# Ring recycling and row indices of the three edge aggregations: the Pool queue takes over the slot waits, the SP relay becomes a row counter plus a final refill

A Trainium2 kernel in raw Bass, reviewed for correctness before it was run.

## The reference

~~~python
import numpy as np
import jax
import jax.numpy as jnp
def _softmax(x, axis=-1):
    return jax.nn.softmax(x, axis=axis)
def _gelu(x):
    return jax.nn.gelu(x, approximate=True)
def _silu(x):
    return jax.nn.silu(x)
def _sigmoid(x):
    return jax.nn.sigmoid(x)
def _layernorm(x, axis=-1, eps=1e-05):
    m = jnp.mean(x, axis=axis, keepdims=True)
    v = jnp.var(x, axis=axis, keepdims=True)
    return (x - m) / jnp.sqrt(v + eps)
def _scatter_add(tgt, idx, src, axis=0):
    return tgt.at[idx].add(src)
def _segment_sum(src, seg, n):
    return jax.ops.segment_sum(src, seg, n)
kernel_name = 'mk_gnn_preln_d2_gnn_r8_27dfb2'
def setup_inputs(seed: int=0):
    np.random.seed(seed)
    _w = jnp.asarray
    def _rec_inputs():
        import jax
        import jax.numpy as jnp
        _gk = jax.random.key(seed)
        x = -0.0002117 + 1 * jax.random.normal(jax.random.fold_in(_gk, 1), (6250, 512), jnp.float32)
        src = jax.random.randint(jax.random.fold_in(_gk, 2), (100000,), 0, 6250, jnp.int32)
        dst = jnp.minimum((6250 * jax.random.uniform(jax.random.fold_in(_gk, 3), (100000,)) ** 2.0).astype(jnp.int32), 49999)
        _o = jnp.argsort(dst, stable=True)
        src = src[_o]
        dst = dst[_o]
        return (x, src, dst)
    x, src, dst = _rec_inputs()
    def _L0_gnn_setup():
        import jax, jax.numpy as jnp
        import numpy as np
        N = 6250
        E = 50000
        IN_FEATS = 512
        HEADS = 8
        OUT_FEATS = 64
        NEG_SLOPE = 0.2
        key = jax.random.key(seed)
        ks = jax.random.split(key, 12)
        HF = HEADS * OUT_FEATS
        s = 1.0 / np.sqrt(IN_FEATS)
        inp = {'feat': jax.random.normal(ks[0], (N, IN_FEATS), dtype=jnp.float32), 'src': jax.random.randint(ks[1], (E,), 0, N, dtype=jnp.int32), 'dst': jax.random.randint(ks[2], (E,), 0, N, dtype=jnp.int32), 'W_src': jax.random.normal(ks[3], (IN_FEATS, HF), dtype=jnp.float32) * s, 'b_src': jax.random.normal(ks[4], (HF,), dtype=jnp.float32) * 0.01, 'W_dst': jax.random.normal(ks[5], (IN_FEATS, HF), dtype=jnp.float32) * s, 'b_dst': jax.random.normal(ks[6], (HF,), dtype=jnp.float32) * 0.01, 'W_val': jax.random.normal(ks[7], (IN_FEATS, HF), dtype=jnp.float32) * s, 'b_val': jax.random.normal(ks[8], (HF,), dtype=jnp.float32) * 0.01, 'attn_l': jax.random.normal(ks[9], (HEADS, OUT_FEATS), dtype=jnp.float32) * 0.1, 'attn_r': jax.random.normal(ks[10], (HEADS, OUT_FEATS), dtype=jnp.float32) * 0.1}
        return inp
    _L0_gnn_all = _L0_gnn_setup()
    _L0_gnn_in = {k: v for k, v in _L0_gnn_all.items() if k in ('W_src', 'b_src', 'W_dst', 'b_dst', 'W_val', 'b_val', 'attn_l', 'attn_r')}
    del _L0_gnn_all
    def _L1_gnn_setup():
        import jax, jax.numpy as jnp
        import numpy as np
        N_NODES = 6250
        N_EDGES = 50000
        D = 512
        SELF_LOOP_W = 2.0
        def _gcn_layer(x, W, b, src, dst, n_nodes):
            h = x @ W
            ones = jnp.ones(src.shape[0], dtype=h.dtype)
            deg = jax.ops.segment_sum(ones, dst, num_segments=n_nodes) + SELF_LOOP_W
            dinv = jnp.where(deg > 0, jax.lax.rsqrt(deg), 0.0)
            norm = dinv[src] * dinv[dst]
            msgs = h[src] * norm[:, None]
            agg = jax.ops.segment_sum(msgs, dst, num_segments=n_nodes)
            agg = agg + h * (SELF_LOOP_W * dinv * dinv)[:, None]
            return agg + b
        key = jax.random.key(seed)
        k0, k1, k2, k3 = jax.random.split(key, 4)
        t_rep = jax.random.normal(k0, (N_NODES, D), dtype=jnp.float32)
        edge_index = jax.random.randint(k1, (2, N_EDGES), 0, N_NODES, dtype=jnp.int64)
        W1 = jax.random.normal(k2, (D, D), dtype=jnp.float32) / np.sqrt(D).astype(np.float32)
        b1 = jnp.zeros((D,), jnp.float32)
        W2 = jax.random.normal(k3, (D, D), dtype=jnp.float32) / np.sqrt(D).astype(np.float32)
        b2 = jnp.zeros((D,), jnp.float32)
        return {'t_rep': t_rep, 'edge_index': edge_index, 'W1': W1, 'b1': b1, 'W2': W2, 'b2': b2}
    _L1_gnn_all = _L1_gnn_setup()
    _L1_gnn_in = {k: v for k, v in _L1_gnn_all.items() if k in ('W1', 'b1', 'W2', 'b2')}
    del _L1_gnn_all
    return {'x': x, 'src': src, 'dst': dst, 'L0_gnn_W_src': _L0_gnn_in['W_src'], 'L0_gnn_b_src': _L0_gnn_in['b_src'], 'L0_gnn_W_dst': _L0_gnn_in['W_dst'], 'L0_gnn_b_dst': _L0_gnn_in['b_dst'], 'L0_gnn_W_val': _L0_gnn_in['W_val'], 'L0_gnn_b_val': _L0_gnn_in['b_val'], 'L0_gnn_attn_l': _L0_gnn_in['attn_l'], 'L0_gnn_attn_r': _L0_gnn_in['attn_r'], 'L1_gnn_W1': _L1_gnn_in['W1'], 'L1_gnn_b1': _L1_gnn_in['b1'], 'L1_gnn_W2': _L1_gnn_in['W2'], 'L1_gnn_b2': _L1_gnn_in['b2']}
def reference(x, src, dst, L0_gnn_W_src, L0_gnn_b_src, L0_gnn_W_dst, L0_gnn_b_dst, L0_gnn_W_val, L0_gnn_b_val, L0_gnn_attn_l, L0_gnn_attn_r, L1_gnn_W1, L1_gnn_b1, L1_gnn_W2, L1_gnn_b2):
    import jax
    import jax.numpy as jnp
    def _L0_gnn_ref(feat, src, dst, W_src, b_src, W_dst, b_dst, W_val, b_val, attn_l, attn_r):
        import jax, jax.numpy as jnp
        import numpy as np
        N = 6250
        E = 50000
        IN_FEATS = 512
        HEADS = 8
        OUT_FEATS = 64
        NEG_SLOPE = 0.2
        feat_src = (feat @ W_src + b_src).reshape(N, HEADS, OUT_FEATS)
        feat_dst = (feat @ W_dst + b_dst).reshape(N, HEADS, OUT_FEATS)
        feat_v = (feat @ W_val + b_val).reshape(N, HEADS, OUT_FEATS)
        el = jnp.einsum('nhf,hf->nh', feat_src, attn_l)
        er = jnp.einsum('nhf,hf->nh', feat_dst, attn_r)
        e = el[src] + er[dst]
        e = jnp.where(e >= 0, e, NEG_SLOPE * e)
        e_max = jax.ops.segment_max(e, dst, num_segments=N)
        e_max = jnp.where(jnp.isfinite(e_max), e_max, 0.0)
        exp_e = jnp.exp(e - e_max[dst])
        denom = jax.ops.segment_sum(exp_e, dst, num_segments=N)
        a = exp_e / jnp.maximum(denom[dst], 1e-16)
        msg = feat_v[src] * a[:, :, None]
        rst = jax.ops.segment_sum(msg, dst, num_segments=N)
        return rst.reshape(N, HEADS * OUT_FEATS)
    def _L1_gnn_ref(t_rep, edge_index, W1, b1, W2, b2):
        import jax, jax.numpy as jnp
        import numpy as np
        N_NODES = 6250
        N_EDGES = 50000
        D = 512
        SELF_LOOP_W = 2.0
        def _gcn_layer(x, W, b, src, dst, n_nodes):
            h = x @ W
            ones = jnp.ones(src.shape[0], dtype=h.dtype)
            deg = jax.ops.segment_sum(ones, dst, num_segments=n_nodes) + SELF_LOOP_W
            dinv = jnp.where(deg > 0, jax.lax.rsqrt(deg), 0.0)
            norm = dinv[src] * dinv[dst]
            msgs = h[src] * norm[:, None]
            agg = jax.ops.segment_sum(msgs, dst, num_segments=n_nodes)
            agg = agg + h * (SELF_LOOP_W * dinv * dinv)[:, None]
            return agg + b
        src, dst = (edge_index[0], edge_index[1])
        x = _gcn_layer(t_rep, W1, b1, src, dst, N_NODES)
        x = jax.nn.relu(x)
        x = _gcn_layer(x, W2, b2, src, dst, N_NODES)
        x = jax.nn.relu(x)
        return x
    edge_index = jnp.stack([src, dst])
    h = jnp.maximum(_layernorm(x, axis=-1), 0.0)
    x = x + _L0_gnn_ref(h, src, dst, L0_gnn_W_src, L0_gnn_b_src, L0_gnn_W_dst, L0_gnn_b_dst, L0_gnn_W_val, L0_gnn_b_val, L0_gnn_attn_l, L0_gnn_attn_r)
    h = jnp.maximum(_layernorm(x, axis=-1), 0.0)
    x = x + _L1_gnn_ref(h, edge_index, L1_gnn_W1, L1_gnn_b1, L1_gnn_W2, L1_gnn_b2)
    return x
_drawn_inputs = setup_inputs
def setup_inputs(seed=0):
    import zlib
    import numpy as np
    out = dict(_drawn_inputs(seed))
    spreads = {'L1_gnn_b1': (0.0, 0.1), 'L1_gnn_b2': (0.0, 0.1)}
    factors = {'L0_gnn_b_src': 8.0,
     'L0_gnn_W_dst': 2.978,
     'L0_gnn_b_dst': 8.0,
     'L0_gnn_b_val': 6.481,
     'L0_gnn_attn_r': 2.827}
    for name, (base, spread) in spreads.items():
        noise = np.random.default_rng([zlib.crc32(name.encode()), seed]).standard_normal(out[name].shape)
        drawn = base * np.exp(spread * noise) if base else spread * noise
        out[name] = jnp.asarray(drawn.astype(out[name].dtype))
    for name, factor in factors.items():
        out[name] = (out[name] * factor).astype(out[name].dtype)
    return out
~~~

## The kernel before

This version passed the check below.

Parts that the change does not touch are left out, as marked.

~~~python
import numpy as np
import concourse.bass as bass
from concourse import mybir
from contextlib import ExitStack
F32 = mybir.dt.float32
BF16 = mybir.dt.bfloat16
F16 = mybir.dt.float16
I32 = mybir.dt.int32
ALU = mybir.AluOpType
ACT = mybir.ActivationFunctionType
AX = mybir.AxisListType
ds = bass.ds
P = 128
N, E, D, H = 6250, 100000, 512, 8
F = D // H
KC = D // P
TILES = -(-N // P)
NP = TILES * P
LAST = N - (TILES - 1) * P
J = -(-E // P)
EP = J * P
SLOTS = 8
BANKS = 4
AW = D + H
# ... lines 25 to 33 left out
CUT = Cut(2)
CHUNK_BLOCKS = -(-J // P)
UNITS = J // 2
RING = (6, 8)
SIXTH = -(-2 ** 16 // 6)
GE = CUT.edges
GROUPS = CUT.groups
SP = CUT.steps
XL = 8
OS = 8
EARLY_X1 = 20
LATE_X1 = 16
IDX = 24
PER_IDX = IDX // 2
GPAD = -(-J // IDX) * IDX
LAG = 2
OFFS = 8
WORD = 1023
MSGS = 3
PAIRS = 3
WB = 12
ROW = 391
ROWS = EP // ROW
SEEK = 7
HALF = 24
XACT = 3
AHEAD = 8
GCOLS = 18
PCOLS = J - GCOLS
PB = -(-PCOLS // P)
Q = 4
ZW = 184
KT = 4
NA = -(-TILES // KT)
EARLY = GCOLS
V1 = 9
V_AT = (V1 + 18, V1 + 25)
EXP_AT = (V1 + 31, V1 + 32)
W_AT = (V1 + 36, V1 + 37, V1 + 37, V1 + 38, V1 + 39, V1 + 39, TILES, TILES)
HT = 4
ER_LOAD = 104
RDEN = 8
XR = 4
SHORT = 3
BIG = 1e38
EPS = 1e-5
SLOPE = 0.2
class Step:
    def __init__(self, k, j, count, inner, turn=None):
        self.k, self.j, self.count, self.inner, self.turn = k, j, count, inner, turn
    def live(self, lag=0):
        return self.inner or 0 <= self.k - lag < self.count
    def past(self, n, lag=0):
        return self.inner or self.k - lag >= n
def pipelined(eng, count, unroll, lag, body, tail=0):
    lo = -(-(lag + unroll) // unroll) * unroll
    hi = lo + (count - tail - lo) // unroll * unroll
# ... lines 91 to 98 left out
def build(nc, x, src, dst, W_src, b_src, W_dst, b_dst, W_val, b_val, attn_l, attn_r, W1, b1, W2, b2, out):
    ctx = ExitStack()
    with ctx:
        def sb(name, shape, dt=F32):
            return ctx.enter_context(nc.sbuf_tensor(name, shape, dt))
        def ps(name, shape):
            return ctx.enter_context(nc.psum_tensor(name, shape, F32))
        def sem(name):
            return ctx.enter_context(nc.semaphore(name))
        def dram(name, shape, dt=F32):
            return nc.dram_tensor(name, shape, dt, kind="Internal").ap()
# ... lines 110 to 146 left out
        x1_stats = sb("x1_stats", [P, 2, 6])
        mv = sb("mv", [P, 2, 2])
        std = sb("std", [P, 2])
        rstd = sb("rstd", [P, 2])
        nmr = sb("nmr", [P, 2])
        epsc = sb("epsc", [P, 1])
        twoc = sb("twoc", [P, 1])
        eler_hots = sb("eler_hots", [P, TILES * 2 * H])
        src_flat = sb("src_flat", [P, SP + SP // 2 + SP], I32)
        need_i = sb("need_i", [P, CUT.blocks], I32)
        slotcol_i = [sb(f"slotcol_i_{name}", [P, CUT.blocks], I32) for name in ("gat", "gcn")]
        ends_row = sb("ends_row", [1, UNITS + 1], I32)
        src_group = sb("src_group", [P, GPAD], I32)
        ndrel = sb("ndrel", [P, 2 * SP])
        slot_i = sb("slot_i", [1, 8 + CUT.blocks * P], I32)
        hist = sb("hist", [P, TILES])
        dinv = sb("dinv", [P, TILES])
        ind = sb("ind", [P, TILES])
        small = sb("small", [P, 8, TILES])
        er_idx = sb("er_idx", [P, TILES], I32)
        zeros = sb("zeros", [P, ZW])[:, :]
        row_idx = sb("row_idx", [P, 2, IDX], I32)
        need_row = src_flat[0:1, 0:SP // 2]
        slot_row = [src_flat[0:1, SP // 2 + n * SP:SP // 2 + (n + 1) * SP] for n in range(2)]
        edgecols_i = sb("edgecols_i", [P, 2], I32)
        edgecols = sb("edgecols", [P, 2])
        stepcols = sb("stepcols", [P, 6, CUT.blocks])
        tail_st = sb("tail_st", [P, 2, H])
        carry = sb("carry", [P, H])
        el = edge[:, 0:J * H].rearrange("p (j h) -> p j h", h=H)
        top = edge[:, J * H:2 * J * H].rearrange("p (j h) -> p j h", h=H)
        w_step = edge[:, 0:SP * 2 * H].rearrange("p (w q) -> p w q", q=2 * H)
        w_rows = edge[:, SP * 2 * H:SP * 2 * H + 2 * GE * H].rearrange("p (b n) -> p b n", b=2)
        msgs = edge[:, SP * 2 * H:SP * 2 * H + MSGS * 2 * AW].rearrange("p (m c n) -> p m c n", m=MSGS, n=AW)
# ... lines 181 to 207 left out
        class Region:
            def __init__(self, ap):
                self.ap, self.at = ap, 0
            def __call__(self, n):
# ... lines 212 to 290 left out
        er_scattered = [sem("er_scattered0"), sem("er_scattered1")]
        w_in = [sem(f"w_in{k}") for k in range(CUT.blocks)]
        dve_prep, pe_prep, er_idx_set, w_exp = map(sem, ("dve_prep", "pe_prep", "er_idx_set", "w_exp"))
        lasts_in, counted, elerT_set, eler_turned = map(sem, ("lasts_in", "counted", "elerT_set", "eler_turned"))
        seek_in = [sem("seek_in0"), sem("seek_in1")]
        w_turned, w_placed, big_zeroed = map(sem, ("w_turned", "w_placed", "big_zeroed"))
        low_kept, src_hot_set, el_summed, a_hot_set, el_masked, el_picked = map(sem, (
            "low_kept", "src_hot_set", "el_summed", "a_hot_set", "el_masked", "el_picked"))
        low_in = [sem(f"low_in{b}") for b in range(4)]
        ht_kept, low_before = low_in, [16 * len(range(n, TILES, HT)) for n in range(HT)]
        gcn_rows_in = [sem(f"gcn_rows_in{u}") for u in range(RING[1])]
        gat_rows_in = [sem(f"gat_rows_in{u}") for u in range(RING[0])]
        idx_in = [sem("idx_in0"), sem("idx_in1")]
        batches = [len(range(b * PER_IDX, UNITS, 2 * PER_IDX)) for b in range(2)]
        agg = []
        for n, (name, c) in enumerate((("gat", 0), ("gcn1", 1), ("gcn2", 1))):
            units = RING[c]
            agg.append(dict(
                weighted=c == 0, units=units, freed=1 + c,
                rows_in=(gat_rows_in, gcn_rows_in)[c], idx_before=[16 * n * batches[b] for b in range(2)],
                rows_before=[32 * (n == 2) * len(range(u, UNITS, units)) for u in range(units)],
                rows_ready=sem(f"{name}_rows_ready"), slot_free=sem(f"{name}_slot_free"),
                dist_set=sem(f"{name}_dist_set"), onehot_set=sem(f"{name}_onehot_set"),
                step_sum=sem(f"{name}_step_sum"), acc_added=sem(f"{name}_acc_added")))
        xb_set, w_ps_set, msg_set = sem("xb_set"), sem("w_ps_set"), sem("msg_set")
        rden_set, xr_scaled, x1_set, x1_stat, x1_var, x1_std, x1_rstd, x1_nmr = map(sem, (
            "rden_set", "xr_scaled", "x1_set", "x1_stat", "x1_var", "x1_std", "x1_rstd", "x1_nmr"))
        xr_in, xr_before = low_in, [low_before[n] + 16 * len(range(n, PCOLS // Q, XR)) for n in range(XR)]
        x1_kept = [sem("x1_kept0"), sem("x1_kept1")]
        mids = []
        for n in ("gcn1", "gcn2"):
            mids.append(dict(
                w_in=sem(f"{n}_w_in"), y_set=sem(f"{n}_y_set"), h_set=sem(f"{n}_h_set"), turned=sem(f"{n}_turned"),
                hT_set=sem(f"{n}_hT_set"), summed=sem(f"{n}_summed"), tab_set=sem(f"{n}_tab_set"),
# ... lines 325 to 344 left out
        def wait_alone(name, eng, which, value):
            eng.wait_ge(which, value)
            eng.sem_inc(waits_passed[name], 1)
        def on_all(vec):
            return vec.rearrange("(a n) -> a n", a=1).broadcast_to([P, D])
# ... lines 350 to 353 left out
        def _(dve):
            def did(ins):
                prep[0] += 1
                ins.then_inc(dve_prep, 1)
                dve.wait_ge(dve_prep, prep[0])
            def issue(ins):
                prep[0] += 1
                ins.then_inc(dve_prep, 1)
            def settle():
                dve.wait_ge(dve_prep, prep[0])
            def turned():
                pe_steps[0] += 1
# ... lines 366 to 633 left out
                    if b == 0:
                        dve.wait_ge(stepdst_in, 16 * CUT.blocks)
                    for k in range(2):
                        issue(dve.tensor_scalar(b_f[:, i % 2, k * GE:(k + 1) * GE], dst_i_of[:, b + k, :],
                                                tile0[:, b + k:b + k + 1], -1.0, ALU.subtract, ALU.mult))
                else:
                    if b == 0:
                        dve.wait_ge(chunks_in, 32)
                    n = min(4, CHUNK_BLOCKS - b) * P
                    issue(dve.tensor_copy(b_f[:, i % 2, 0:n], src_i_of[:, b * P:b * P + n]))
                marks[f"block{i}"] = prep[0]
            dve.wait_ge(ends_kept, 16)
            issue(dve.memset(src_group[:, J:GPAD], 0))
            to_turn(0)
            for i, (side, b) in enumerate(turns):
                if i + 1 < len(turns):
                    to_turn(i + 1)
                turned()
                if side == "dst":
                    got = tr[i % 2][:, :].rearrange("p (b c w) -> p b w c", b=2, c=2)
                    for k in range(2):
                        n_w = min(P, SP - (b + k) * P)
                        at = slice((b + k) * P * 2, ((b + k) * P + n_w) * 2)
                        issue(dve.tensor_copy(ndrel[:, at].rearrange("p (w c) -> p w c", c=2), got[:, k, 0:n_w, :]))
                else:
# ... lines 659 to 695 left out
            def aggregate_weighted(a):
                offs, need, slot = [None], [None], [None]
                def step(s):
                    if s.j % OFFS == 0:
                        if s.live():
# ... lines 701 to 708 left out
                    if s.live():
                        weights = w_ps[s.j // WB][:, s.j % WB, :].rearrange("p (c h) -> p c h", c=2)
                        if s.j % WB == 0:
                            dve.wait_ge(w_ps_set, s.turn * 2 + (s.j // WB + 1))
                        if s.j % 2 == 0:
                            dve.wait_ge(a["rows_ready"], need[0][s.j % OFFS // 2] & WORD)
                        got = rows_wmat[:, ds(slot[0][s.j % OFFS], 2 * AW)].rearrange("p (c n) -> p c n", c=2)
                        dve.tensor_tensor(msgs[:, s.j % MSGS, :, 0:D].rearrange("p c (h f) -> p c h f", f=F),
                                          got[:, :, 0:D].rearrange("p c (h f) -> p c h f", f=F),
                                          weights.unsqueeze(3).to_broadcast([P, 2, H, F]), ALU.mult).then_inc(msg_set, 1)
                    if s.live(LAG):
                        w, bank = s.k - LAG, (s.j - LAG) % PAIRS
                        dve.wait_ge(a["step_sum"], w + 1)
                        if s.past(1, LAG):
                            dve.wait_ge(a["acc_added"], 2 * w)
# ... lines 724 to 728 left out
            def aggregate(a):
                offs = [None]
                def step(s):
                    if s.j % OFFS == 0:
                        offs[0] = load_offs(s.k)
                    if s.live(LAG):
                        w, bank = s.k - LAG, (s.j - LAG) % BANKS
                        dve.wait_ge(a["step_sum"], w + 1)
                        if s.past(1, LAG):
                            dve.wait_ge(a["acc_added"], w)
                        o = offs[0][s.j % OFFS]
                        dve.tensor_tensor(big[:, ds(o, D)], big[:, ds(o, D)], sum_ps[bank][:, :], ALU.add).then_inc(a["acc_added"], 1)
                pipelined(dve, SP, OFFS, LAG, step)
            dve.wait_ge(tabs_in, 64)
            dve.wait_ge(big_zeroed, 1)
            aggregate_weighted(agg[0])
# ... lines 745 to 751 left out
            dve.wait_ge(bval_in, 16)
            dve.wait_ge(agg[0]["acc_added"], 2 * SP)
            den = big[:, :].rearrange("p (t n) -> p t n", n=AW)[:, :, D:AW]
            def invert(lo, hi, before):
# ... lines 756 to 800 left out
            dve.wait_ge(b_in[0], 16)
            dve.wait_ge(agg[1]["acc_added"], SP)
            def between(s):
                if s.live():
# ... lines 805 to 821 left out
            for t in range(EARLY_X1):
                finish(t, x1_early(t))
            dve.wait_ge(x1_in[0], 16 * LATE_X1 + x1_before[0])
            for k in range(TILES - EARLY_X1):
                if k >= LATE_X1 and k % 2 == 0:
                    n = 1 + (k - LATE_X1) // 2
                    dve.wait_ge(x1_in[n], 16 * min(2, TILES - EARLY_X1 - k) + x1_before[n])
                finish(k + EARLY_X1, gcn_ring[:, late_slot(k), :])
        def load_x(eng, c):
# ... lines 831 to 833 left out
        def _(sp):
# ... lines 835 to 886 left out
            sp.wait_ge(h_set, TILES)
            sp.wait_ge(dve_prep, marks["ends_of_units"])
            sp.dma_start(ends_tab, g_i[0]).then_inc(ends_kept, 16)
            src_chunks = src_rows.rearrange("g (c e) -> (g c) e", e=P)
# ... lines 891 to 894 left out
            for n in range(HT):
                sp.wait_ge(ht_kept[n], 16 * len(range(n, TILES, HT)))
            sp.wait_ge(dve_prep, marks["low_T"])
            by_block = low_tab.rearrange("(b r) n -> r b n", r=P)
            for bank, lo, n, rows_in in low_blocks():
                sp.dma_start(by_block[0:rows_in, lo:lo + n, :], low_T[0:rows_in, lo:lo + n, :]).then_inc(low_kept, 16)
            sp.wait_ge(low_kept, 16 * len(low_blocks()))
            def load_tabs():
                sp.wait_ge(ends_kept, 16)
                sp.wait_ge(tabs_kept, 48)
                sp.dma_start(ends_row[:, 0:UNITS], ends_tab).then_inc(tabs_in, 16)
                for n in range(2):
                    sp.dma_start(slot_row[n], slot_tab[n].rearrange("b p -> (b p)")[0:SP].rearrange(
                        "(a n) -> a n", a=1)).then_inc(tabs_in, 16)
                with nc.allow_non_contiguous_dma(reason="the count of every second step"):
                    sp.dma_start(need_row, need_tab.rearrange("b p -> (b p)")[0:SP].rearrange(
                        "(a n two) -> a n two", a=1, two=2)[:, :, 1]).then_inc(tabs_in, 16)
            def load_idx(at, b):
                sp.dma_start(row_idx[:, b, :], src_group[:, ds(at, IDX)]).then_inc(idx_in[b], 16)
            def load_x1(k):
                done = x1_in[0] if k < LATE_X1 else x1_in[1 + (k - LATE_X1) // 2]
                t = k + EARLY_X1
                sp.dma_start(gcn_ring[:, late_slot(k), :], x1_tab[t * P:(t + 1) * P, :]).then_inc(done, 16)
            def relay(a, done, refill=False):
                units, freed, free = a["units"], a["freed"], [None]
                def step(s):
                    g, u = s.k, s.j % units
                    if s.j % 4 == 0:
                        lo = freed if not s.inner and g == 0 else 0
                        n = 4 if s.inner else min(4, UNITS - g)
                        _, ends = nc.values_load_multi_w_load_instructions(
                            ends_row[:, ds(g + lo - freed, n - lo)], engines=(mybir.EngineType.SP,), min_val=1,
                            max_val=SP, skip_runtime_bounds_check_because="clamped when the table is made")
                        free[0] = (None,) * lo + tuple(ends)
                    sp.wait_ge(a["rows_in"][u], s.turn * (2 * PER_IDX // units * 32) + (s.j // units * 32 + 32 + a["rows_before"][u]))
                    sp.sem_inc(a["rows_ready"], 1)
                    if s.j % PER_IDX == 0 and (s.inner or g + PER_IDX < UNITS):
                        load_idx((s.turn * 2 + (s.j // PER_IDX + 1)) * IDX, (s.j // PER_IDX + 1) % 2)
                    if s.past(freed):
                        sp.wait_ge(done, free[0][s.j % 4] & WORD)
                        sp.sem_inc(a["slot_free"], 1)
                        if refill and not s.inner and g - freed >= UNITS - units:
                            for c in range(2):
                                load_x1(2 * (g - freed - (UNITS - units)) + c)
                pipelined(sp, UNITS, 2 * PER_IDX, 0, step)
                if refill:
                    sp.wait_ge(done, SP)
                    for k in range(LATE_X1 - 2 * freed, LATE_X1):
                        load_x1(k)
            def load_low(s):
                if s.past(4):
                    sp.wait_ge(src_hot_set, (s.k - 3) * (KT - 1))
                    sp.wait_ge(far_dist, s.k - 3)
                if not s.inner and s.k == ER_LOAD:
                    all_landed(sp, er_scattered, TILES)
                    sp.dma_start(er.rearrange("p j h -> p (j h)"),
                                 er_tab[0:EP, :].rearrange("(p j) h -> p (j h)", j=J)).then_inc(er_in, 16)
                sp.dma_start(low_all[:, s.j, :], low_tab[ds(s.k * Q, Q), :].rearrange("q n -> (q n)").rearrange(
                    "(a n) -> a n", a=1).broadcast_to([P, Q * P])).then_inc(low_in[s.j], 16)
            pipelined(sp, PCOLS // Q, 4, 0, load_low, tail=PCOLS // Q - ER_LOAD)
            with nc.allow_non_contiguous_dma(reason="one step of the tables per partition"):
                sp.dma_start(need_tab.rearrange("b p -> p b"), need_i[:, :]).then_inc(tabs_kept, 16)
                for n in range(2):
                    sp.dma_start(slot_tab[n].rearrange("b p -> p b"), slotcol_i[n][:, :]).then_inc(tabs_kept, 16)
            sp.wait_ge(dve_prep, marks["tables"])
            load_idx(0, 0)
            all_landed(sp, el_in, GCOLS)
            load_tabs()
            by_part = w_tab.rearrange("g n -> (g n)").rearrange("(p n) -> p n", p=P)
            for half, at in enumerate(halves):
                at = slice(at.start * H, at.stop * H)
                sp.wait_ge(w_exp, half + 1)
                sp.dma_start(by_part[:, at], edge[:, at]).then_inc(w_kept, 16)
            sp.wait_ge(tabs_in, 64)
            relay(agg[0], msg_set)
            load_idx(0, 0)
            sp.wait_ge(msg_set, SP)
            sp.wait_ge(agg[0]["onehot_set"], SP)
            def load_xr(t, slot):
                sp.dma_start(xr_ring[:, slot, :], x[ds(t * P, P), :]).then_inc(xr_in[slot], 16)
            for t in range(2):
                load_xr(t, t)
            sp.dma_start(wmat[:, :, 0:D], W1.rearrange("(k p) n -> p k n", p=P)).then_inc(mids[0]["w_in"], 16)
            for t in range(2, XR):
                load_xr(t, t)
            def keep_table(m, tab, s, lag):
                if s.live(lag):
                    t, par = s.k - lag, (s.j - lag) % 2
                    sp.wait_ge(m["tab_set"], t + 1)
                    sp.dma_start(tab[ds(t * P, P), :], rows[:, 6 + par, :]).then_inc(m["kept"][par], 16)
            def residual(s):
                if s.live(2):
# ... lines 987 to 991 left out
                        load_xr(ahead, (s.j + 2) % XR)
                    elif ahead == TILES - 1:
                        sp.dma_start(xr_ring[0:LAST, ahead % XR, :], x[ahead * P:N, :]).then_inc(xr_in[ahead % XR], 16)
                keep_table(mids[0], h2_tab, s, 5)
            pipelined(sp, TILES, XR, 5, residual, tail=3)
            sp.wait_ge(xb_set, TILES)
            sp.dma_start(bias[:, :], on_all(b1)).then_inc(b_in[0], 16)
            sp.wait_ge(x1_set, TILES)
            sp.dma_start(b2_row, on_all(b2)).then_inc(b_in[1], 16)
            sp.wait_ge(mids[0]["summed"], TILES)
            sp.dma_start(wmat[:, :, 0:D], W2.rearrange("(k p) n -> p k n", p=P)).then_inc(mids[1]["w_in"], 16)
            all_kept(sp, x1_kept)
            relay(agg[1], agg[1]["step_sum"])
            load_idx(0, 0)
            for t in range(8):
                sp.dma_start(x1_early(t), x1_tab[t * P:(t + 1) * P, :]).then_inc(x1_early_in, 16)
            def between(s):
                keep_table(mids[1], h3_tab, s, 0)
            pipelined(sp, TILES, 2, 0, between)
            all_kept(sp, mids[1]["kept"])
            sp.wait_ge(b_added, TILES)
            for t in range(8, EARLY_X1):
                sp.dma_start(x1_early(t), x1_tab[t * P:(t + 1) * P, :]).then_inc(x1_early_in, 16)
            relay(agg[2], agg[2]["step_sum"], refill=True)
            for t in range(TILES):
                sp.wait_ge(out_set, t + 1)
                n = min(P, N - t * P)
                sp.dma_start(out[t * P:t * P + n, :], acc(t)[0:n, :]).then_inc(out_kept, 16)
                if EARLY_X1 <= t < TILES - LATE_X1:
                    load_x1(t - EARLY_X1 + LATE_X1)
            sp.wait_ge(out_kept, 16 * TILES)
        @block.gpsimd
        def _(pool):
            pool.memset(pad_i[:, 0, :], 0).then_inc(pad_set, 1)
            pool.memset(pad_i[:, 1, :], NP - 1).then_inc(pad_set, 1)
            pool.memset(first(TILES - 1), 0.0).then_inc(pad_set, 1)
# ... lines 1028 to 1046 left out
            for g in range(TILES // SEEK):
                pool.wait_ge(dve_prep, marks[f"rows{g}"])
                if g >= 2:
                    pool.wait_ge(counted, SEEK * (g - 1))
                for t in range(g * SEEK, (g + 1) * SEEK):
                    pool.indirect_dma_start(seek_ring[:, t % (2 * SEEK), :], None, by_row, bass.IndirectOffsetOnAxis(
                        ap=er_idx[:, t:t + 1], axis=0)).then_inc(seek_in[g % 2], 16)
            pool.wait_ge(h_set, TILES)
            pool.iota(step_of, pattern=[[1, CUT.blocks * P]], base=0, channel_multiplier=0).then_inc(step_of_set, 1)
            def collect_dst():
                pool.wait_ge(dve_prep, marks["gidx"])
                for b in range(CUT.blocks):
                    pool.indirect_dma_start(dst_i_of[:, b, :], None, dst_rows,
                                            bass.IndirectOffsetOnAxis(ap=gidx[:, b:b + 1], axis=0)).then_inc(stepdst_in, 16)
            pool.wait_ge(el_kept, 16)
            pool.wait_ge(edges_in, 16)
            def collect(lo, hi):
                for n in range(lo, hi):
# ... lines 1065 to 1067 left out
                    pool.indirect_dma_start(el[:, at, :], None, el_tab, bass.IndirectOffsetOnAxis(
                        ap=src_flat[:, at:at + 1], axis=0)).then_inc(el_in[n // AHEAD % 2], 16)
            collect(0, EARLY)
            pool.wait_ge(er_idx_set, 1)
# ... lines 1072 to 1079 left out
            pool.wait_ge(dst_in, 16)
            pool.indirect_dma_start(carry[:, :], None, er_node, bass.IndirectOffsetOnAxis(
                ap=dst_i[:, 0:1], axis=0)).then_inc(er_first_in, 16)
            collect(EARLY, GCOLS)
            pool.wait_ge(dve_prep, marks["tables"])
            pool.memset(big[:, ringed:], 0.0).then_inc(big_zeroed, 1)
            pool.wait_ge(w_kept, 32)
            for b in range(CUT.blocks):
                if b >= 2:
                    pool.wait_ge(w_turned, 4 * (b - 1))
                pool.indirect_dma_start(w_rows[:, b % 2, :], None, w_tab,
                                        bass.IndirectOffsetOnAxis(ap=gidx[:, b:b + 1], axis=0)).then_inc(w_in[b], 16)
            def gather(tab, a, ring):
                def step(s):
                    g, u, b = s.k, s.j % a["units"], s.j // PER_IDX
                    if s.past(a["units"]):
                        wait_alone("pool", pool, a["slot_free"], g - a["units"] + 1)
                    if s.j % PER_IDX == 0:
                        wait_alone("pool", pool, idx_in[b], s.turn * 16 + (16 + a["idx_before"][b]))
                    for i in range(2):
                        n = s.j % PER_IDX * 2 + i
                        pool.indirect_dma_start(
                            ring[:, 2 * u + i, :], None, tab,
                            bass.IndirectOffsetOnAxis(ap=row_idx[:, b, n:n + 1], axis=0)).then_inc(a["rows_in"][u], 16)
                pipelined(pool, UNITS, 2 * PER_IDX, 0, step)
            pool.wait_ge(dve_prep, marks["tables"])
            all_kept(pool, v_kept)
            gather(v_tab, agg[0], gat_ring)
            def residual(s):
                if s.live():
                    t = s.k
                    wait_alone("pool", pool, xr_scaled, t + 1)
                    wait_alone("pool", pool, xb_set, t + 1)
                    pool.tensor_tensor(acc(t), acc(t), xr_ring[:, s.j, :], ALU.add).then_inc(x1_set, 1)
            pipelined(pool, TILES, XR, 0, residual)
            pool.wait_ge(x1_set, TILES)
            all_kept(pool, mids[0]["kept"])
            gather(h2_tab, agg[1], gcn_ring)
            all_kept(pool, mids[1]["kept"])
            gather(h3_tab, agg[2], gcn_ring)
        @block.scalar
        def _(act):
            for c in range(XACT):
                load_x(act, c)
            act.wait_ge(const_set, 11)
            act.activation(std[:, 0:1], epsc[:, 0:1], ACT.Sqrt)
            def load_ht(t, slot):
                act.dma_start(ht_ring[:, slot, :], ht_tab[ds(t, 1), :, :].rearrange("a p n -> p (a n)")).then_inc(ht_in[slot], 16)
            def deviations(n, at):
                act.wait_ge(ln_set, 9 * n + 7)
                act.activation(ln[:, 3, at], ln[:, 1, at], ACT.Sqrt, bias=epsc[:, 0:1]).then_inc(std_set, 1)
                act.wait_ge(ln_set, 9 * n + 9)
# ... lines 1132 to 1155 left out
            for n in range(HT):
                act.wait_ge(ht_kept[n], 16 * len(range(n, TILES, HT)))
            act.wait_ge(h_set, TILES)
            for n in range(HT):
                load_ht(n, n)
            def value(s):
# ... lines 1162 to 1168 left out
                act.wait_ge(v_set, t + 1)
                act.dma_start(v_tab[ds(t * P, P), :], rows[:, par, :]).then_inc(v_kept[par], 16)
            pipelined(act, V1, HT, 0, value)
            act.wait_ge(dve_prep, marks["hist"])
            act.activation(small[:, 6, :], hist[:, :], ACT.Sqrt, bias=twoc[:, 0:1]).then_inc(std_set, 1)
            def far(s):
# ... lines 1175 to 1183 left out
            def exponentials(half):
                at = halves[half]
                act.wait_ge(dve_prep, marks[f"arg{half}"])
                act.activation(el[:, at, :], el[:, at, :], ACT.Exp).then_inc(w_exp, 1)
            def place_odd(n):
                b, lo = divmod(n, 2)
                n_w, q = min(P, SP - b * P), 2 * lo + 1
                if n == 0:
                    act.wait_ge(dve_prep, marks["tables"])
                    act.wait_ge(w_kept, 32)
                act.wait_ge(w_turned, 4 * b + q + 1)
# ... lines 1195 to 1209 left out
            def make_onehots(a):
                def step(s):
                    n = s.k
                    if s.past(1):
# ... lines 1214 to 1218 left out
                    if s.past(2):
                        act.wait_ge(a["step_sum"], n - 1)
                    if a["weighted"]:
                        act.activation(msgs[:, s.j % MSGS, :, D:AW], w_step[:, ds(n, 1), :].rearrange("p w (c h) -> p (w c) h", c=2),
# ... lines 1223 to 1277 left out
            make_onehots(agg[2])
            act.wait_ge(agg[2]["acc_added"], SP)
            def finish(s):
                act.activation(acc(s.k), acc(s.k), ACT.Relu, scale=dinv[:, ds(s.k, 1)]).then_inc(relu_set, 1)
            pipelined(act, TILES, 7, 0, finish)
        @block.tensor
        def _(pe):
            pe.wait_ge(ident_set, 2)
            pe.wait_ge(dve_prep, marks["lasts"])
            pe.matmul(hist_ps[:, 0:ROWS - 1], ones[0:1, :], lasts, start=True, stop=True).then_inc(pe_prep, 1)
            def turn(bank, slot, done):
                for k in range(KC):
                    last = nc.tensor.transpose(bank[:, k * P:(k + 1) * P], rows[:, slot, k * P:(k + 1) * P], ident[:, :])
                last.then_inc(done, 1)
            def product(bank, slot, rhs, done):
                for k in range(KC):
                    last = nc.tensor.matmul(bank, rows[:, slot, k * P:(k + 1) * P], rhs(k), start=(k == 0), stop=(k == KC - 1))
                last.then_inc(done, 1)
            for k in range(TILES + 8):
                if k < TILES:
# ... lines 1298 to 1337 left out
            values(4)
            pe.wait_ge(dve_prep, marks["pos"])
            pe.matmul(misc[:, 0:TILES], shift[:, :], small[:, 1, :], start=True, stop=True)
            pe.matmul(misc[:, P:P + TILES - 1], last_hot[:, :], small[0:1, 1, 1:TILES], start=True, stop=True).then_inc(pe_prep, 1)
            values(1)
            pe.wait_ge(dve_prep, marks["low"])
            pe.wait_ge(dve_prep, marks["hist"])
            for bank, lo, n, rows_in in low_blocks():
                for b in range(n):
# ... lines 1347 to 1356 left out
            values(1)
            pe.wait_ge(dve_prep, marks["from"])
            for b in range(blocks):
                for g in range(blocks):
# ... lines 1361 to 1363 left out
            values(1)
            pe.wait_ge(dve_prep, marks["slots"])
            for b in range(blocks):
                last = pe.matmul(mm[0][0:1, b * P:(b + 1) * P], stepcols[:, 5, b:b + 1], ident[:, :], start=True, stop=True)
            last.then_inc(pe_prep, 1)
            values(V1 - values_done[0])
            pe.wait_ge(dve_prep, marks["slots_out"])
            def pick(s):
                g, par, bank = s.k, s.j % 2, s.j
# ... lines 1373 to 1384 left out
            def turn_blocks():
                turns = [4] * (CUT.blocks // 2) + [min(4, CHUNK_BLOCKS - b) for b in range(0, CHUNK_BLOCKS, 4)]
                for i, n in enumerate(turns):
                    pe.wait_ge(dve_prep, marks[f"block{i}"])
                    for k in range(n):
                        last = pe.transpose(tr[i % 2][:, k * P:(k + 1) * P], b_f[:, i % 2, k * P:(k + 1) * P], ident[:, :])
# ... lines 1391 to 1408 left out
            for n in range(2):
                values(V_AT[n] - values_done[0])
                pe.wait_ge(dve_prep, marks["ends"][n])
                for i in range(2):
                    last = pe.transpose(misc[0:H, i * P:(i + 1) * P], tail_st[:, i, :], ident[:, :])
                last.then_inc(pe_prep, 1)
                pe.wait_ge(dve_prep, marks["carried"][n])
                lo = n
                pe.transpose(misc[:, 2 * P:2 * P + H], carry_row[:, 2, lo:lo + P], ident[0:H, 0:H]).then_inc(pe_prep, 1)
# ... lines 1418 to 1420 left out
            def aggregate_weighted(a):
                def step(s):
                    w, bank = s.k, s.j % PAIRS
                    pe.wait_ge(a["onehot_set"], w + 1)
                    pe.wait_ge(msg_set, w + 1)
                    if s.past(PAIRS):
                        pe.wait_ge(a["acc_added"], 2 * (w - PAIRS + 1))
                    for n in range(2):
                        for bank_ps, lo, hi in ((sum_ps[bank], 0, AW // 2), (half_ps[bank], AW // 2, AW)):
                            last = pe.matmul(bank_ps[:, 0:hi - lo], onehot[:, s.j % 2, n, :], msgs[:, s.j % MSGS, n, lo:hi],
                                             start=(n == 0), stop=(n == 1))
                    last.then_inc(a["step_sum"], 1)
                pipelined(pe, SP, 4 * PAIRS, 0, step)
            def aggregate(a):
                need, slot = [None], [None]
                def step(s):
                    w, bank = s.k, s.j % BANKS
                    if s.j == 0:
# ... lines 1439 to 1444 left out
                    if s.j % 2 == 0:
                        pe.wait_ge(a["rows_ready"], need[0][s.j // 2] & WORD)
                    pe.wait_ge(a["onehot_set"], w + 1)
                    if s.past(BANKS):
                        pe.wait_ge(a["acc_added"], w - BANKS + 1)
                    for n in range(2):
                        last = pe.matmul(sum_ps[bank][:, :], onehot[:, s.j % 2, n, :], edge[:, ds(slot[0][s.j] + n * D, D)],
                                         start=(n == 0), stop=(n == 1))
                    last.then_inc(a["step_sum"], 1)
                pipelined(pe, SP, OFFS, 0, step)
            all_placed(pe)
# ... lines 1456 to 1478 left out
_INS = ["x", "src", "dst", "L0_gnn_W_src", "L0_gnn_b_src", "L0_gnn_W_dst", "L0_gnn_b_dst", "L0_gnn_W_val", "L0_gnn_b_val",
        "L0_gnn_attn_l", "L0_gnn_attn_r", "L1_gnn_W1", "L1_gnn_b1", "L1_gnn_W2", "L1_gnn_b2"]
def kernel(**inputs):
# ... lines 1482 to 1485 left out
    for name in _INS:
        a = np.ascontiguousarray(inputs[name])
        arrays[name] = a
        args.append(nc.dram_tensor(name, a.shape, mybir.dt.from_np(a.dtype), kind="ExternalInput").ap())
    out = nc.dram_tensor("out", [N, D], F32, kind="ExternalOutput").ap()
# ... lines 1491 to 1493 left out
~~~

## The change

The change removes a hop from the gather loop. The Pool queue loads the step count at which each unit is finished and waits directly on the consumer's semaphore, where it used to wait for SP to relay a `slot_free` count. Index columns are read straight from `src_group` in a fully unrolled loop, so the double-buffered `row_idx` copies and their semaphores disappear. SP keeps only the counting of landed rows, and after the last aggregation it reloads x1 tiles into the ring slots as each final unit is finished.

~~~diff
--- before.py
+++ after.py
@@ -42,11 +42,9 @@
 XL = 8
 OS = 8
 EARLY_X1 = 20
 LATE_X1 = 16
-IDX = 24
-PER_IDX = IDX // 2
-GPAD = -(-J // IDX) * IDX
+ENDS = 16
 LAG = 2
 OFFS = 8
 WORD = 1023
 MSGS = 3
@@ -155,18 +153,17 @@
         src_flat = sb("src_flat", [P, SP + SP // 2 + SP], I32)
         need_i = sb("need_i", [P, CUT.blocks], I32)
         slotcol_i = [sb(f"slotcol_i_{name}", [P, CUT.blocks], I32) for name in ("gat", "gcn")]
         ends_row = sb("ends_row", [1, UNITS + 1], I32)
-        src_group = sb("src_group", [P, GPAD], I32)
+        src_group = sb("src_group", [P, J], I32)
         ndrel = sb("ndrel", [P, 2 * SP])
         slot_i = sb("slot_i", [1, 8 + CUT.blocks * P], I32)
         hist = sb("hist", [P, TILES])
         dinv = sb("dinv", [P, TILES])
         ind = sb("ind", [P, TILES])
         small = sb("small", [P, 8, TILES])
         er_idx = sb("er_idx", [P, TILES], I32)
         zeros = sb("zeros", [P, ZW])[:, :]
-        row_idx = sb("row_idx", [P, 2, IDX], I32)
         need_row = src_flat[0:1, 0:SP // 2]
         slot_row = [src_flat[0:1, SP // 2 + n * SP:SP // 2 + (n + 1) * SP] for n in range(2)]
         edgecols_i = sb("edgecols_i", [P, 2], I32)
         edgecols = sb("edgecols", [P, 2])
@@ -299,18 +296,16 @@
         low_in = [sem(f"low_in{b}") for b in range(4)]
         ht_kept, low_before = low_in, [16 * len(range(n, TILES, HT)) for n in range(HT)]
         gcn_rows_in = [sem(f"gcn_rows_in{u}") for u in range(RING[1])]
         gat_rows_in = [sem(f"gat_rows_in{u}") for u in range(RING[0])]
-        idx_in = [sem("idx_in0"), sem("idx_in1")]
-        batches = [len(range(b * PER_IDX, UNITS, 2 * PER_IDX)) for b in range(2)]
         agg = []
         for n, (name, c) in enumerate((("gat", 0), ("gcn1", 1), ("gcn2", 1))):
             units = RING[c]
             agg.append(dict(
-                weighted=c == 0, units=units, freed=1 + c,
-                rows_in=(gat_rows_in, gcn_rows_in)[c], idx_before=[16 * n * batches[b] for b in range(2)],
+                weighted=c == 0, units=units,
+                rows_in=(gat_rows_in, gcn_rows_in)[c],
                 rows_before=[32 * (n == 2) * len(range(u, UNITS, units)) for u in range(units)],
-                rows_ready=sem(f"{name}_rows_ready"), slot_free=sem(f"{name}_slot_free"),
+                rows_ready=sem(f"{name}_rows_ready"),
                 dist_set=sem(f"{name}_dist_set"), onehot_set=sem(f"{name}_onehot_set"),
                 step_sum=sem(f"{name}_step_sum"), acc_added=sem(f"{name}_acc_added")))
         xb_set, w_ps_set, msg_set = sem("xb_set"), sem("w_ps_set"), sem("msg_set")
         rden_set, xr_scaled, x1_set, x1_stat, x1_var, x1_std, x1_rstd, x1_nmr = map(sem, (
@@ -642,9 +637,8 @@
                     n = min(4, CHUNK_BLOCKS - b) * P
                     issue(dve.tensor_copy(b_f[:, i % 2, 0:n], src_i_of[:, b * P:b * P + n]))
                 marks[f"block{i}"] = prep[0]
             dve.wait_ge(ends_kept, 16)
-            issue(dve.memset(src_group[:, J:GPAD], 0))
             to_turn(0)
             for i, (side, b) in enumerate(turns):
                 if i + 1 < len(turns):
                     to_turn(i + 1)
@@ -908,40 +902,25 @@
                         "(a n) -> a n", a=1)).then_inc(tabs_in, 16)
                 with nc.allow_non_contiguous_dma(reason="the count of every second step"):
                     sp.dma_start(need_row, need_tab.rearrange("b p -> (b p)")[0:SP].rearrange(
                         "(a n two) -> a n two", a=1, two=2)[:, :, 1]).then_inc(tabs_in, 16)
-            def load_idx(at, b):
-                sp.dma_start(row_idx[:, b, :], src_group[:, ds(at, IDX)]).then_inc(idx_in[b], 16)
             def load_x1(k):
                 done = x1_in[0] if k < LATE_X1 else x1_in[1 + (k - LATE_X1) // 2]
                 t = k + EARLY_X1
                 sp.dma_start(gcn_ring[:, late_slot(k), :], x1_tab[t * P:(t + 1) * P, :]).then_inc(done, 16)
-            def relay(a, done, refill=False):
-                units, freed, free = a["units"], a["freed"], [None]
-                def step(s):
-                    g, u = s.k, s.j % units
-                    if s.j % 4 == 0:
-                        lo = freed if not s.inner and g == 0 else 0
-                        n = 4 if s.inner else min(4, UNITS - g)
-                        _, ends = nc.values_load_multi_w_load_instructions(
-                            ends_row[:, ds(g + lo - freed, n - lo)], engines=(mybir.EngineType.SP,), min_val=1,
-                            max_val=SP, skip_runtime_bounds_check_because="clamped when the table is made")
-                        free[0] = (None,) * lo + tuple(ends)
-                    sp.wait_ge(a["rows_in"][u], s.turn * (2 * PER_IDX // units * 32) + (s.j // units * 32 + 32 + a["rows_before"][u]))
+            def count_rows(a):
+                for g in range(UNITS):
+                    u = g % a["units"]
+                    sp.wait_ge(a["rows_in"][u], a["rows_before"][u] + g // a["units"] * 32 + 32)
                     sp.sem_inc(a["rows_ready"], 1)
-                    if s.j % PER_IDX == 0 and (s.inner or g + PER_IDX < UNITS):
-                        load_idx((s.turn * 2 + (s.j // PER_IDX + 1)) * IDX, (s.j // PER_IDX + 1) % 2)
-                    if s.past(freed):
-                        sp.wait_ge(done, free[0][s.j % 4] & WORD)
-                        sp.sem_inc(a["slot_free"], 1)
-                        if refill and not s.inner and g - freed >= UNITS - units:
-                            for c in range(2):
-                                load_x1(2 * (g - freed - (UNITS - units)) + c)
-                pipelined(sp, UNITS, 2 * PER_IDX, 0, step)
-                if refill:
-                    sp.wait_ge(done, SP)
-                    for k in range(LATE_X1 - 2 * freed, LATE_X1):
-                        load_x1(k)
+            def refill(done, units):
+                _, ends = nc.values_load_multi_w_load_instructions(
+                    ends_row[:, UNITS - units:UNITS], engines=(mybir.EngineType.SP,), min_val=1,
+                    max_val=SP, skip_runtime_bounds_check_because="clamped when the table is made")
+                for n in range(units):
+                    sp.wait_ge(done, ends[n] & WORD)
+                    for c in range(2):
+                        load_x1(2 * n + c)
             def load_low(s):
                 if s.past(4):
                     sp.wait_ge(src_hot_set, (s.k - 3) * (KT - 1))
                     sp.wait_ge(far_dist, s.k - 3)
@@ -955,20 +934,17 @@
             with nc.allow_non_contiguous_dma(reason="one step of the tables per partition"):
                 sp.dma_start(need_tab.rearrange("b p -> p b"), need_i[:, :]).then_inc(tabs_kept, 16)
                 for n in range(2):
                     sp.dma_start(slot_tab[n].rearrange("b p -> p b"), slotcol_i[n][:, :]).then_inc(tabs_kept, 16)
-            sp.wait_ge(dve_prep, marks["tables"])
-            load_idx(0, 0)
             all_landed(sp, el_in, GCOLS)
             load_tabs()
             by_part = w_tab.rearrange("g n -> (g n)").rearrange("(p n) -> p n", p=P)
             for half, at in enumerate(halves):
                 at = slice(at.start * H, at.stop * H)
                 sp.wait_ge(w_exp, half + 1)
                 sp.dma_start(by_part[:, at], edge[:, at]).then_inc(w_kept, 16)
             sp.wait_ge(tabs_in, 64)
-            relay(agg[0], msg_set)
-            load_idx(0, 0)
+            count_rows(agg[0])
             sp.wait_ge(msg_set, SP)
             sp.wait_ge(agg[0]["onehot_set"], SP)
             def load_xr(t, slot):
                 sp.dma_start(xr_ring[:, slot, :], x[ds(t * P, P), :]).then_inc(xr_in[slot], 16)
@@ -1000,10 +976,10 @@
             sp.dma_start(b2_row, on_all(b2)).then_inc(b_in[1], 16)
             sp.wait_ge(mids[0]["summed"], TILES)
             sp.dma_start(wmat[:, :, 0:D], W2.rearrange("(k p) n -> p k n", p=P)).then_inc(mids[1]["w_in"], 16)
             all_kept(sp, x1_kept)
-            relay(agg[1], agg[1]["step_sum"])
-            load_idx(0, 0)
+            count_rows(agg[1])
+            sp.wait_ge(agg[1]["step_sum"], SP)
             for t in range(8):
                 sp.dma_start(x1_early(t), x1_tab[t * P:(t + 1) * P, :]).then_inc(x1_early_in, 16)
             def between(s):
                 keep_table(mids[1], h3_tab, s, 0)
@@ -1011,9 +987,10 @@
             all_kept(sp, mids[1]["kept"])
             sp.wait_ge(b_added, TILES)
             for t in range(8, EARLY_X1):
                 sp.dma_start(x1_early(t), x1_tab[t * P:(t + 1) * P, :]).then_inc(x1_early_in, 16)
-            relay(agg[2], agg[2]["step_sum"], refill=True)
+            count_rows(agg[2])
+            refill(agg[2]["step_sum"], agg[2]["units"])
             for t in range(TILES):
                 sp.wait_ge(out_set, t + 1)
                 n = min(P, N - t * P)
                 sp.dma_start(out[t * P:t * P + n, :], acc(t)[0:n, :]).then_inc(out_kept, 16)
@@ -1088,24 +1065,27 @@
                 if b >= 2:
                     pool.wait_ge(w_turned, 4 * (b - 1))
                 pool.indirect_dma_start(w_rows[:, b % 2, :], None, w_tab,
                                         bass.IndirectOffsetOnAxis(ap=gidx[:, b:b + 1], axis=0)).then_inc(w_in[b], 16)
-            def gather(tab, a, ring):
-                def step(s):
-                    g, u, b = s.k, s.j % a["units"], s.j // PER_IDX
-                    if s.past(a["units"]):
-                        wait_alone("pool", pool, a["slot_free"], g - a["units"] + 1)
-                    if s.j % PER_IDX == 0:
-                        wait_alone("pool", pool, idx_in[b], s.turn * 16 + (16 + a["idx_before"][b]))
-                    for i in range(2):
-                        n = s.j % PER_IDX * 2 + i
+            def gather(tab, a, ring, done):
+                units, ends = a["units"], None
+                for g in range(UNITS):
+                    u, past = g % units, g - units
+                    if past >= 0:
+                        if past % ENDS == 0:
+                            _, ends = nc.values_load_multi_w_load_instructions(
+                                ends_row[:, past:min(past + ENDS, UNITS - units)], engines=(mybir.EngineType.Pool,),
+                                min_val=1, max_val=SP, skip_runtime_bounds_check_because="clamped when the table is made")
+                        wait_alone("pool", pool, done, ends[past % ENDS] & WORD)
+                    for c in range(2):
+                        n = 2 * g + c
                         pool.indirect_dma_start(
-                            ring[:, 2 * u + i, :], None, tab,
-                            bass.IndirectOffsetOnAxis(ap=row_idx[:, b, n:n + 1], axis=0)).then_inc(a["rows_in"][u], 16)
-                pipelined(pool, UNITS, 2 * PER_IDX, 0, step)
+                            ring[:, 2 * u + c, :], None, tab,
+                            bass.IndirectOffsetOnAxis(ap=src_group[:, n:n + 1], axis=0)).then_inc(a["rows_in"][u], 16)
+            pool.wait_ge(tabs_in, 64)
             pool.wait_ge(dve_prep, marks["tables"])
             all_kept(pool, v_kept)
-            gather(v_tab, agg[0], gat_ring)
+            gather(v_tab, agg[0], gat_ring, msg_set)
             def residual(s):
                 if s.live():
                     t = s.k
                     wait_alone("pool", pool, xr_scaled, t + 1)
@@ -1113,11 +1093,11 @@
                     pool.tensor_tensor(acc(t), acc(t), xr_ring[:, s.j, :], ALU.add).then_inc(x1_set, 1)
             pipelined(pool, TILES, XR, 0, residual)
             pool.wait_ge(x1_set, TILES)
             all_kept(pool, mids[0]["kept"])
-            gather(h2_tab, agg[1], gcn_ring)
+            gather(h2_tab, agg[1], gcn_ring, agg[1]["step_sum"])
             all_kept(pool, mids[1]["kept"])
-            gather(h3_tab, agg[2], gcn_ring)
+            gather(h3_tab, agg[2], gcn_ring, agg[2]["step_sum"])
         @block.scalar
         def _(act):
             for c in range(XACT):
                 load_x(act, c)
~~~

## The check

The check is the build for the chip, then a run in the instruction-level simulator with its race detector on. The run must end, and the outputs must be finite and agree with the reference within bounds. The ways it can end:

A. it passes
B. a data race: two accesses to the same memory (SBUF, PSUM or DRAM) that nothing orders, a PSUM bank conflict among them
C. a semaphore race: a wait that different increments can meet, or an increment or clear that is not ordered with a wait and can change what the wait sees
D. deadlock or hang: instructions wait on each other for ever, whether the build finds the cycle, the simulator stops, or the run times out
E. NaN or inf turns up in an output or on the way
F. wrong values: finite, but they differ from the reference by more than the check allows
G. a read of memory that was never written or still holds another tile's data, or an access out of bounds
H. the build refuses the kernel: no space, an operand or instruction that the hardware rules do not allow, or a check of the builder such as low-precision accumulation
I. the chip stops the program with an error

## The review, before the run

Sizes: J = 782, UNITS = 391, TILES = 49, rings of 6 and 8 units. `GE` is 256, so a group is exactly one unit. SP must be even for the `"(a n two)"` view of the need table. 391 + 49 = 440 fits.

**Slot reuse in `gather`.** Unit g overwrites the slot of unit `past = g - units` after `wait_alone("pool", pool, done, ends[past % ENDS] & WORD)`. The old path made the same test through SP, `ends_row[g - freed]` and then `slot_free >= g - units + 1`. Batches start at multiples of 16 and are cut at `UNITS - units`, so the indices match. The consumers (DVE through `msg_set`, PE through `step_sum`) increment once per finished step. Safe.

**`rows_in[u]`.** SP waits for `rows_before + g // units * 32 + 32`, the same numbers as before. The next round's increments follow SP's wait through `rows_ready`, the consumer's need wait, `done`, and Pool. The third gather follows `mids[1]["kept"]`, whose DMAs SP issues after `count_rows(agg[1])`. No ambiguous wait is visible.

**Indices.** `src_group` is complete at `marks["tables"]`, and Pool waits for that. The last column read is 2*390+1 = 781, inside [P, 782], so the dropped padding memset is not needed.

**`ends_row` on Pool.** The new `pool.wait_ge(tabs_in, 64)` covers all four table loads. SP issues them before the `w_kept` stores that Pool already waited for, so there is no cycle.

**Registers.** Sixteen values are live on Pool, perhaps 32 during a reload. DVE already holds about 20. Probably fine.

**Lost SP wait.** `sp.wait_ge(dve_prep, marks["tables"])` also stood before `load_tabs`, which overwrites partition 0 of `src_flat` through `need_row` and `slot_row`. The Pool gathers that read `src_flat` are covered by `all_landed(sp, el_in, GCOLS)`. A DVE or ACT read of `src_flat` in the last pick steps would now be unordered, because `load_low` waits only to three steps behind. The readers are in omitted lines, so this stays open.

**`refill`, the place that deserves least trust.** The old code used `ends` only up to unit UNITS-1-freed. For the last two units of the third aggregation it used `sp.wait_ge(done, SP)` before `load_x1(12..15)`. No earlier code ever read `ends_row[390]`. The new loop waits `ends[n] & WORD` for all eight final units.

A step is a (group, destination tile) pair. With sorted destinations and every tile counted, the last unit ends at 391 + 48 = 439 steps at most. `pad_i` holds `NP - 1`, which also falls in tile 48. The loops still run 440 steps, so step 439 would be a spare.

The spare step still executes `edge[:, ds(slot[0][s.j] + n * D, D)]` on PE. `gidx` must stay below 391 for the indirect loads of `w_tab`, so the spare most likely points at group 390. Its one-hot may be zero, but the read of the ring is real.

Unit 390 sits in ring slots 12 and 13 (390 % 8 = 6). `late_slot` should give those slots to k = 14 and 15. SP would issue these two DMAs at `step_sum >= 439`, while PE's step 439 reads the same bytes. That read completes only with count 440, so nothing orders the two. Only a table that charges the spare step to unit 390, giving 440, closes this, and the visible code does not show it. "clamped when the table is made" bounds the value at SP and does not raise 439.

The Pool waits escape this problem because `past` stops at 384.

**Output path and numerics.** `x1_in[0]` still receives 16 loads, and later refills wait on `out_set`. The added `step_sum >= SP` wait after `count_rows(agg[1])` is only stricter. Arithmetic is unchanged.

Chances: A 0.36, B 0.48, C 0.03, D 0.03, E 0.01, F 0.03, G 0.01, H 0.04, I 0.01.

Forecast: B

## The result

The version failed with a data race.

~~~text
RaceCondition: Single-core race (core 0)
WRITE(edge) without proper synchronization with prior op READ(edge) which is PE instruction #14230, but this WRITE is only synchronized with PE instructions through #14229. The current op is SDMA packets on HWDGE queue of SP (qSPDynamicHW) engines 0,1,2,3,4,5,6,7,8,9,10,11,12,13,14,15 (#516 on engine 0).
Prior Instruction I-27784 :  PE Matmult out=[dt.float32@tr1_set:[[512, 128], [1, 512]]] in=[dt.float32@edge_set:R[PE_tmp_27782][[12512, 128], [1, 512]], dt.float32@eler_hots_set+256:[[784, 128], [1, 128]]] start_tensor_calc=True stop_tensor_calc=False tile_size=(128, 128) tile_position=(0, 0) 
Current Instruction I-7806 :  SP DMACopy wait:S[gcn2_step_sum]>=R[SP_tmp_7803] out=[dt.float32@edge_set+6144:[[12512, 128], [1, 512]]] in=[dt.float32@x1_tab_set+2228224:[[512, 128], [1, 512]]] queue=qSPDynamicHW mode=Copy oob_is_err=True cce_op=AluOpType.bypass single_packet=False ant_dge_precooked=True  update:S[x_in0]+=16
~~~

## The repair

A later version passed the same check. Against the failing version:

~~~diff
--- before.py
+++ after.py
@@ -908,22 +908,22 @@
                 t = k + EARLY_X1
                 sp.dma_start(gcn_ring[:, late_slot(k), :], x1_tab[t * P:(t + 1) * P, :]).then_inc(done, 16)
             def count_rows(a):
                 for g in range(UNITS):
                     u = g % a["units"]
                     sp.wait_ge(a["rows_in"][u], a["rows_before"][u] + g // a["units"] * 32 + 32)
                     sp.sem_inc(a["rows_ready"], 1)
             def refill(done, units):
                 _, ends = nc.values_load_multi_w_load_instructions(
-                    ends_row[:, UNITS - units:UNITS], engines=(mybir.EngineType.SP,), min_val=1,
+                    ends_row[:, UNITS - units:UNITS - 1], engines=(mybir.EngineType.SP,), min_val=1,
                     max_val=SP, skip_runtime_bounds_check_because="clamped when the table is made")
                 for n in range(units):
-                    sp.wait_ge(done, ends[n] & WORD)
+                    sp.wait_ge(done, ends[n] & WORD if n < units - 1 else SP)
                     for c in range(2):
                         load_x1(2 * n + c)
             def load_low(s):
                 if s.past(4):
                     sp.wait_ge(src_hot_set, (s.k - 3) * (KT - 1))
                     sp.wait_ge(far_dist, s.k - 3)
                 if not s.inner and s.k == ER_LOAD:
                     all_landed(sp, er_scattered, TILES)
                     sp.dma_start(er.rearrange("p j h -> p (j h)"),
~~~

## Why

**The conflict.** The writer is an x1 load from `refill`. Its source offset is 2228224 = 34 * 128 * 512, so t = 34, and with `t = k + EARLY_X1` k is 14. That is `load_x1(2 * n + c)` with n = 7 and c = 0. Its destination, `edge_set+6144`, is column 12 * 512, which is ring slot 12 if `gcn_ring` lies at the start of `edge`. Unit 390 lies at 390 % 8 = 6, so its two gathered columns occupy slots 12 and 13. The wait on the instruction is `S[gcn2_step_sum]>=R[SP_tmp_7803]`, a register value: `ends[7] & WORD`, loaded from `ends_row[390]`.

The reader is a PE matmul with a register address in `edge`, start true and stop false. This is the n = 0 matmul of a step in `aggregate`. Its one-hot starts at column 256, which fits an odd step if the one-hot buffers lie at the start of `eler_hots`.

**Why nothing orders them.** PE increments `step_sum` on the n = 1 matmul of each step. The write is synchronised through #14229 and the read is #14230. So the awaited count was met by the step just before one that still read slot 12. Had the register held SP, every PE step of this aggregation would have been covered. The last unit's entry in the table is therefore smaller than the count that `step_sum` reaches when the last step reading its slot has finished.

The old relay never used that entry. It indexed `ends_row` by `g - freed`, at most 388 for the GCN passes and 389 for the first aggregation. It loaded k = 12 to 15 only after `sp.wait_ge(done, SP)`. The change put units 389 and 390 on the table too. Loads 0 to 13 come earlier in SP's order and were not flagged, although PE reads other parts of `edge` at later steps. So the report is not merely an effect of PE's register address.

**A likely reason for the short count.** With sorted destinations, 391 units and 49 tiles give at most 391 + 48 = 439 real steps. An even SP would be 440. Step 439 would be a spare one; it is odd, as the one-hot offset suggests. It still executes `edge[:, ds(slot[0][s.j] + n * D, D)]`. `Cut` and the making of the table are not printed, and the message does not give the register's value. That the count was 439 and SP 440 is therefore an inference.

**The repair.** The line that cures the fault is `sp.wait_ge(done, ends[n] & WORD if n < units - 1 else SP)`. For unit 390 SP now waits until all SP steps have incremented `step_sum`, so every PE read of the ring in this aggregation is complete. This is a real ordering, not a silenced check.

Shortening the slice to `UNITS - units:UNITS - 1` only avoids loading a value that is no longer used. The unrolled `gather`, `src_group` in place of `row_idx`, and `count_rows` stay as they were, and the later version passed. They are not the cause. In Pool's waits `past` ends at 384 or 382, so they never use the last entry.

**Not settled.** The old version waited for SP for unit 389 as well. The repaired one still trusts the table there. It passed on the checked inputs, and whether the entry holds for every edge list is not shown.

## On a chip

The missing order is real on a chip: the architecture page of the Trainium skill calls unsynchronised concurrent access to the same memory a real hazard, and the DMA could replace slot 12 before PE has read it. If the reading step is a spare one with an all-zero one-hot, finite x1 data would add nothing and the output would survive; if it is a real step, the sum would be wrong. The code shown does not decide between the two, and no chip run is shown.

## The review in hindsight

The review was right, and it named the line, the slots and the loads. The deciding step was setting the new `refill` beside the old one: "No earlier code ever read `ends_row[390]`." From there it counted 439 real steps against 440 executed. It also asked what a spare step still does, namely a real read of the ring even if its one-hot is zero. The predicted slot 12 and k = 14 are the tool's offset 6144 and t = 34.

The forecast was held back to 0.48 because the making of the table is left out, which was a fair reservation. The other open point, the lost wait before `load_tabs`, was not restored by the repair. The later version passed, so on that run it was not a fault.

## What to carry to other kernels

When a change replaces a wait for a whole loop's count with a per-item count from a table, check the first and last entries that the old code never used. Count the steps that execute, padding included, against the items the table accounts for. A padding step that contributes nothing may still read its operands, so check that the refill of any buffer it reads is ordered after that read.
